# A change to a kernel

A Trainium2 kernel in raw Bass for eight cores. Each change is traced through the code before it is run; then its result is given, and at the end why.

## The inputs

From the reference program:

~~~python
kernel_name = 'mk_recurrent_d1_jaxref_2048_3717c6'
~~~

The reference program's inputs, by name, type and shape, before any split over the cores:

~~~text
L0_attn_x: float32 [4, 4096, 2048]
L0_attn_nu_log: float32 [256]
L0_attn_theta_log: float32 [256]
L0_attn_B_re: float32 [256, 2048]
L0_attn_B_im: float32 [256, 2048]
L0_attn_C_re: float32 [2048, 256]
L0_attn_C_im: float32 [2048, 256]
L0_attn_D: float32 [2048]
L0_ffn_w_router: float32 [2048]
L0_ffn_b_router: float32 []
L0_ffn_norm1_w: float32 [2048]
L0_ffn_wv: float32 [2048, 2048]
L0_ffn_bv: float32 [2048]
L0_ffn_wo: float32 [2048, 2048]
L0_ffn_norm2_w: float32 [2048]
L0_ffn_w_gate: float32 [2048, 5632]
L0_ffn_w_up: float32 [2048, 5632]
L0_ffn_w_down: float32 [5632, 2048]
~~~

## The kernel

This version passes the check below. Parts that the changes do not touch are left out, as marked.

~~~python
import numpy as np
import contextlib
import concourse.bass as bass
import concourse.mybir as mybir
from concourse.bass_utils import run_bass_kernel_spmd
F32 = mybir.dt.float32
BF16 = mybir.dt.bfloat16
U8 = mybir.dt.uint8
AL = mybir.AluOpType
AF = mybir.ActivationFunctionType
D = 2048
NK = 16
T = 2048
TS = 1024
NSUB = 2
FFC = 44
NG = 2
NR = 5
NWT = 32 + 2 * FFC + 3 * NK
L = 512
NCH = T // L
INV_D = float(np.float32(1.0 / D))
TWOPI = float(np.float32(2 * np.pi))
PI = float(np.pi)
C_NU, C_TH, C_MAG, C_COS, C_SIN = 0, 2, 4, 6, 8
C_S1, C_S2 = 10, 12
C_SW = 14
C_GR, C_GIM = 16, 18
C_BS = 20
C_T1, C_GAM = 24, 26
C_WR, C_WI = 28, 30
STARTS = [4, 7, 10, 12, 14, 16, 19, 21]
def stream_tile(w):
    if w < 64:
        return w % 32
    return 32 + (w - 64) % (NWT - 32)
def w_p3(s, e):
    return 32 * s + e
def w_p4(s, d):
    return 32 * s + NK + d
def w_p5(s, j):
    return 64 + (NWT - 32) * s + 2 * j
def w_p6(s, d):
    return 64 + (NWT - 32) * s + 2 * FFC + 3 * d
def unit_bank(u):
    return [0, 1, 2, 3, 6, 4, 5][u % 7] if u < 32 else (u - 32) % 6
def unit_ahead(u):
    return max(w for w in range(u) if unit_bank(w) == unit_bank(u))
DVE_CAST = [2, 5, 8, 11, 14]
NCA = NK - len(DVE_CAST)
def act_casts(k):
    return k + 1 - dve_casts(k)
def dve_casts(k):
    return len([t for t in DVE_CAST if t <= k])
def gu_pair(s, n):
    return n % 3 if s == 0 else (n + 2) % 4
def dn_bank(d):
    return 4 if d % 2 == 0 else 0
def xh_no(s, d):
    if s == 0:
        return d if d < 8 else None
    return None if 4 <= d < 10 else 8 + d if d < 4 else 2 + d
def hsq_no(s, d):
    return NK + NK * s + d
def st_tiles(e):
    return [e] if e < 4 else [2 * e - 4, 2 * e - 3] if e < 10 else []
def nb_tiles(j):
    return range(0) if j < 1 or j > 10 else range(4 * j - 4, 4 * j) if j < 3 else range(3 * j - 1, 3 * j + 2)
R_START = 24
def u_units(c):
    return 2 * c
def build_nc():
    nc = bass.Bass("TRN2", target_bir_lowering=False)
    xT = nc.dram_tensor("xT", [D, T], F32, kind="ExternalInput")
    xNB = nc.dram_tensor("xNB", [D, T], F32, kind="ExternalInput")
    xTok = nc.dram_tensor("xTok", [TS, D], F32, kind="ExternalInput")
    xNBTok = nc.dram_tensor("xNBTok", [T, D], F32, kind="ExternalInput")
    wst = nc.dram_tensor("wst", [NWT, 128, 2048], F32, kind="ExternalInput")
    Bcat = nc.dram_tensor("Bcat", [128, NK * 512], F32, kind="ExternalInput")
    vparams = nc.dram_tensor("vparams", [128, 64], F32, kind="ExternalInput")
    router_w = nc.dram_tensor("router_w", [128, 16], F32, kind="ExternalInput")
    lru_in = nc.dram_tensor("lru_in", [128, 4], F32, kind="ExternalInput")
    brouter = nc.dram_tensor("brouter", [128, 1], F32, kind="ExternalInput")
    cmask = nc.dram_tensor("cmask", [128, 1], F32, kind="ExternalInput")
    out_d = nc.dram_tensor("out", [D, T], F32, kind="ExternalOutput")
    hsp = nc.dram_tensor("hspill", [D, T], F32)
    rowsp = nc.dram_tensor("rowspill", [3, TS], F32)
    nbrow = nc.dram_tensor("nbrow", [2 * NCH, L], F32)
    m_bc = nc.alloc_sbuf_tensor("m_bc", [128, T], F32)
    r_bc = nc.alloc_sbuf_tensor("r_bc", [128, T], F32)
    rr1_bc = nc.alloc_sbuf_tensor("rr1_bc", [128, T], F32)
    mask_bc = nc.alloc_sbuf_tensor("mask_bc", [128, T], U8)
    Hbf = nc.alloc_sbuf_tensor("Hbf", [128, 4 * T], BF16)
    vp = nc.alloc_sbuf_tensor("vp", [128, 64], F32)
    small = nc.alloc_sbuf_tensor("small", [128, 32], F32)
    ones_f = nc.alloc_sbuf_tensor("ones_f", [128, 128], F32)
    ones_bf = nc.alloc_sbuf_tensor("ones_bf", [128, 128], BF16)
    negones_bf = nc.alloc_sbuf_tensor("negones_bf", [128, 1], BF16)
    cmask_sb = nc.alloc_sbuf_tensor("cmask_sb", [128, 1], F32)
    br_sb = nc.alloc_sbuf_tensor("br_sb", [128, 1], F32)
    sw_sb = nc.alloc_sbuf_tensor("sw_sb", [128, 16], F32)
    tm = nc.alloc_sbuf_tensor("tm", [128, 80], F32)
    sw_t = nc.alloc_sbuf_tensor("sw_t", [128, 16], F32)
    arena = nc.alloc_sbuf_tensor("arena", [128, 164 * 256], F32)
    arena_bf = arena.ap().bitcast(BF16)
    def arF(off_kb, cols):
        return arena[:, off_kb * 256:off_kb * 256 + cols]
    def arB(off_kb, cols):
        return arena_bf[:, off_kb * 512:off_kb * 512 + cols]
    ps = [nc.alloc_psum_tensor("ps%d" % i, [128, 512], F32) for i in range(8)]
# ... lines 111 to 140 left out
    nbst = arF(22, 12 * 32)
    nbtm = [tm[:, 8 * c:8 * c + 8] for c in range(NCH)]
    st1, mv1 = arF(104, 12 * NK), arF(108, 16)
    nbm, nbr = arF(136, L), arF(138, L)
    xc_buf = [0, 1, 0, 1, 0, 0, 0, 0]
    xc_use = [1, 1, 2, 2, 3, 4, 5, 6]
    es = contextlib.ExitStack()
    def sem(name):
        return es.enter_context(nc.semaphore(name))
    vp_in = sem("vp_in")
    small_in = sem("small_in")
    x0_in = [sem("x0_in%d" % i) for i in range(NK)]
    xl_in = [sem("xl_in%d" % i) for i in range(6)]
    rt_in = [sem("rt_in0"), sem("rt_in1")]
# ... lines 155 to 157 left out
    h6_in = [sem("h6_in0"), sem("h6_in1")]
    w_in = [sem("w_in%d" % i) for i in range(NR)]
    b_in = sem("b_in")
    xc_in = [[sem("xc_in%d%d" % (b, i)) for i in range(4)] for b in range(2)]
# ... lines 162 to 173 left out
    sm_mm = sem("sm_mm")
    m_rdy = sem("m_rdy")
    row_cp = sem("row_cp")
    tm_var = sem("tm_var")
    tm_root = sem("tm_root")
    w1_set = sem("w1_set")
    c_mm = sem("c_mm")
    c_rd = sem("c_rd")
    var_rdy = sem("var_rdy")
    rr_dve = sem("rr_dve")
# ... lines 184 to 197 left out
    hsq_rdy = sem("hsq_rdy")
    hsq_mm = sem("hsq_mm")
    rms_dve = sem("rms_dve")
    rms_rdy = sem("rms_rdy")
# ... lines 202 to 206 left out
    nb_acc = sem("nb_acc")
    nrow_out = sem("nrow_out")
    nb_in = sem("nb_in")
    nb_free = sem("nb_free")
    u_mm = sem("u_mm")
    u_ev = sem("u_ev")
    nb_var = sem("nb_var")
    nb_root = sem("nb_root")
    h_made = sem("h_made")
    g_mm = sem("g_mm")
# ... lines 217 to 224 left out
    def smc(c, w=1):
        return small[:, c:c + w]
    def o_tile(s, d):
        if xh_no(s, d) is None:
            return x0[d] if s == 0 else xl[(2 * NK + d - 4) % 6]
        return xh[xh_no(s, d) % 4]
    def spill_sem(s, d):
        if xh_no(s, d) is None:
            return (spilled_x0, 128) if s == 0 else (spilled_xl[d - 4], 16)
        return spilled[xh_no(s, d) % 4], 16 * (xh_no(s, d) // 4 + 1)
    def tensor(E):
        def weights(w):
            E.wait_ge(w_in[w % NR], 16 * (w // NR + 1))
            return ring[w % NR]
        def square_sum(n, bank, first, last):
            E.wait_ge(hsq_rdy, n + 1)
            for q in range(2):
                mm = E.matmul(ps[bank + q][:, :], ones_bf[:, :], hsq[n % 2][:, q * 512:(q + 1) * 512],
                              start=first, stop=last)
            mm.then_inc(hsq_mm, 1)
        def x_sum():
            E.wait_ge(acc_rdy, 1)
            for q in range(2):
                E.matmul(ps[6 + q][:, :], ones_f[:, :], accS[:, q * 512:(q + 1) * 512],
                         start=True, stop=True).then_inc(sm_mm, 1)
        def u_pair(c, pr):
            buf = xc[xc_buf[c]]
            E.wait_ge(u_ev, u_units(c) + pr)
            for i in range(2):
                for k in range(NK):
                    if i == 0 and k % 4 == 0:
                        E.wait_ge(xc_in[xc_buf[c]][k // 4], 16 * xc_use[c])
                    p = k * 512 + (pr + 2 * i) * 128
                    mm = E.matmul(ps[6 + i][:, :], bcat[:, p:p + 128], buf[:, k * L:(k + 1) * L],
                                  start=k == 0, stop=k == NK - 1)
            mm.then_inc(u_mm, 1)
        def b_sums():
            E.wait_ge(b_in, 16)
            for pl in range(4):
                for k in range(NK):
                    p = k * 512 + pl * 128
                    mm = E.matmul(ps[6][:, pl:pl + 1], bcat[:, p:p + 128], negones_bf[:, :],
                                  start=k == 0, stop=k == NK - 1)
            mm.then_inc(bs_mm, 1)
        def c_sum(e, wt):
            for k in range(NK):
                mm = E.matmul(ps[7][:, 2 * e:2 * e + 2], wt[:, k * 128:(k + 1) * 128], w1n[:, 2 * k:2 * k + 2],
                              start=k == 0, stop=k == NK - 1)
            mm.then_inc(c_mm, 1)
        E.wait_ge(ones_set, 1)
        E.wait_ge(w1_set, 1)
        first = [weights(w_p3(0, e)) for e in range(2)]
        for e in range(2):
            c_sum(e, first[e])
        for k in range(NK):
            if k in DVE_CAST:
                E.wait_ge(h1_dve, dve_casts(k))
            else:
                E.wait_ge(h1_rdy, act_casts(k))
            for u in range(4):
                mm = E.matmul(ps[unit_bank(u)][:, :], first[u // 2][:, k * 128:(k + 1) * 128],
                              h1_pl[k][:, u % 2 * 512:(u % 2 + 1) * 512], start=k == 0, stop=k == NK - 1)
                if k == NK - 1:
                    mm.then_inc(p_mm, 1)
            square_sum(k, 4, k == 0, k == NK - 1)
        E.wait_ge(c_rd, 2)
        x_sum()
        for s in range(NSUB):
            for e in range(2 if s == 0 else 0, NK):
                wt = weights(w_p3(s, e))
                if s == 0:
                    if e == 2:
                        E.wait_ge(m_rdy, 1)
                    E.wait_ge(c_rd, e)
                    c_sum(e, wt)
                for q in range(2):
                    u = 64 * s + 2 * e + q
                    if u in (5, 6):
                        E.wait_ge(var_rdy, u - 4)
                    elif u >= 7:
                        E.wait_ge(p_ev, unit_ahead(u) + 1)
                    for k in range(NK):
                        if s == 1 and e == 0 and q == 0:
                            E.wait_ge(h1_rdy, NCA + k + 1)
                        mm = E.matmul(ps[unit_bank(u)][:, :], wt[:, k * 128:(k + 1) * 128],
                                      h1_pl[k][:, q * 512:(q + 1) * 512], start=k == 0, stop=k == NK - 1)
                    mm.then_inc(p_mm, 1)
                if s == 1 and e < 2:
                    square_sum(hsq_no(0, NK - 2 + e), 6, False, e == 1)
            for d in range(NK):
                wt = weights(w_p4(s, d))
                for q in range(2):
                    u = 64 * s + 32 + 2 * d + q
                    E.wait_ge(p_ev, unit_ahead(u) + 1)
                    for e in range(NK):
                        if d == 0:
                            E.wait_ge(v_rdy, 32 * s + 2 * e + q + 1)
                        mm = E.matmul(ps[unit_bank(u)][:, :], wt[:, e * 128:(e + 1) * 128],
                                      v_pl[e][:, q * 512:(q + 1) * 512], start=e == 0, stop=e == NK - 1)
                    mm.then_inc(p_mm, 1)
                if d >= 2:
                    if d == 2 and s == 0:
                        E.wait_ge(p_ev, 32)
                    elif d == 2:
                        E.wait_ge(rms_dve, 1)
                    square_sum(hsq_no(s, d - 2), 6, d == 2, False)
        for s in range(NSUB):
            for j in range(FFC):
                wg = weights(w_p5(s, j))
                if j == 0:
                    E.wait_ge(h2_rdy, NK * (s + 1))
# ... lines 336 to 352 left out
                if s == 0 and j == 0:
                    square_sum(hsq_no(1, NK - 2), 6, False, False)
                    square_sum(hsq_no(1, NK - 1), 6, False, True)
                if s == 0 and j == 2:
                    E.wait_ge(rms_dve, 2)
                    b_sums()
                if s == 0 and j == STARTS[0]:
                    E.wait_ge(bs_ev, 1)
                if s == 0 and j - 1 in STARTS:
                    u_pair(STARTS.index(j - 1), 1)
                if s == 0 and j == R_START:
                    E.wait_ge(u_ev, u_units(2 * NCH))
                    E.wait_ge(w_sum, 1)
                    E.matmul(ps[6][:, 0:1], ones_f[:, :], sw_t[:, 0:1], start=True, stop=True).then_inc(s2_mm, 1)
                if s == 0 and j - R_START - NK in (0, 1):
# ... lines 368 to 373 left out
                    mm.then_inc(r_mm, 1)
                wu = weights(w_p5(s, j) + 1)
                for q in range(2):
                    bank = 2 * gu_pair(s, 2 * j + q) + 1
# ... lines 378 to 380 left out
                    mm.then_inc(up_mm, 1)
                if s == 0 and j in STARTS:
                    u_pair(STARTS.index(j), 0)
            for d in range(NK):
                b0 = dn_bank(d)
                for q in range(2):
# ... lines 387 to 392 left out
                    if s == 0 and d == 0:
                        E.wait_ge(u_ev, u_units(2 * NCH))
                    for t in range(3):
                        wd = weights(w_p6(s, d) + t)
# ... lines 397 to 411 left out
    def vector(E):
        def decay_part(step):
            E.wait_ge(act_set, [1, 2, 4, 5][step])
            if step == 0:
                E.tensor_single_scalar(smc(C_S2, 2), smc(C_S2, 2), 0.0, AL.max)
                E.drain()
                E.tensor_tensor(smc(C_MAG, 2), smc(C_S2, 2), smc(C_S1, 2), AL.add).then_inc(dve_set, 1)
            elif step == 1:
                E.tensor_tensor(smc(C_GAM, 2), smc(C_MAG, 2), smc(C_MAG, 2), AL.mult)
                E.drain()
                E.tensor_scalar(smc(C_GAM, 2), smc(C_GAM, 2), -1.0, 1.0, AL.mult, AL.add)
                E.drain()
                E.tensor_single_scalar(smc(C_GAM, 2), smc(C_GAM, 2), 0.0, AL.max).then_inc(dve_set, 1)
            elif step == 2:
                for i in range(8):
                    E.tensor_single_scalar(smc(C_S2, 2), smc(C_S1, 2), PI, AL.is_gt)
                    E.drain()
                    E.scalar_tensor_tensor(smc(C_S1, 2), smc(C_S2, 2), -TWOPI, smc(C_S1, 2), AL.mult, AL.add)
                    E.drain()
                E.sem_inc(dve_set, 1)
            else:
                E.tensor_tensor(smc(C_COS, 2), smc(C_S2, 2), smc(C_S2, 2), AL.mult)
                E.drain()
                E.tensor_scalar(smc(C_COS, 2), smc(C_COS, 2), -2.0, 1.0, AL.mult, AL.add)
                E.drain()
        def mean_of_first():
            for q in range(2):
                cc = q * 512
                E.wait_ge(sm_mm, q + 1)
                mm = E.tensor_single_scalar(m_bc[:, cc:cc + 512], ps[6 + q][:, :], INV_D, AL.mult)
            mm.then_inc(m_rdy, 1)
            E.drain()
        def norms_of_first():
            for q in range(2):
                cs = slice(q * 512, (q + 1) * 512)
                E.tensor_tensor(rowQ[:, cs], m_bc[:, cs], m_bc[:, cs], AL.mult)
                E.drain()
                if q == 0:
                    E.wait_ge(hsq_mm, NK)
                E.scalar_tensor_tensor(r_bc[:, cs], ps[4 + q][:, :], INV_D, rowQ[:, cs],
                                       AL.mult, AL.subtract).then_inc(var_rdy, 1)
                E.drain()
                E.tensor_scalar(rr1_bc[:, cs], r_bc[:, cs], 1.0 + 1e-6, 1e-11, AL.mult, AL.add)
                E.drain()
                E.reciprocal(rr1_bc[:, cs], rr1_bc[:, cs]).then_inc(rr_dve, 1)
        def scale_of_first():
            for q in range(2):
                cs = slice(q * 512, (q + 1) * 512)
                E.tensor_single_scalar(r_bc[:, cs], r_bc[:, cs], 1e-5, AL.add)
            E.drain()
            for q in range(2):
                cs = slice(q * 512, (q + 1) * 512)
                E.reciprocal(r_bc[:, cs], r_bc[:, cs]).then_inc(r_dve, 1)
        def c_read(e):
            E.wait_ge(c_mm, max(e + 1, 2))
            E.tensor_copy(cpair, ps[7][:, 2 * e:2 * e + 2]).then_inc(c_rd, 1)
            E.drain()
            E.tensor_tensor(negc[:, e:e + 1], cpair[:, 0:1], cpair[:, 1:2], AL.add)
            E.drain()
        var, t0, rv = tm[:, 24:32], tm[:, 32:40], tm[:, 48:56]
        rc, rc2 = tm[:, 56:64], tm[:, 64:72]
        def token_var():
            for i in range(8):
                E.bn_aggr(mv1[:, 2 * i:2 * i + 2], st1[:, 24 * i:24 * i + 24])
            E.drain()
            E.tensor_copy(tm[:, 72:80], mv1[:, 0:16:2])
            E.tensor_copy(var, mv1[:, 1:16:2])
            E.drain()
            E.tensor_single_scalar(t0, var, 1e-5, AL.add)
            E.drain()
            E.reciprocal(rc, t0)
            E.drain()
            E.tensor_tensor(rv, var, rc, AL.mult)
            E.drain()
            E.tensor_single_scalar(rv, rv, 1e-6, AL.add)
            E.drain()
            E.reciprocal(t0, rv)
            E.drain()
            E.tensor_tensor(rc2, t0, rc, AL.mult).then_inc(tm_var, 1)
        def router_acc(t):
            k, acc = t % NK, xh[2 + t // NK]
            E.wait_ge(rt_in[t % 2], 16 * (t // 2 + 1))
            if k == 0:
                E.tensor_single_scalar(acc, xh[t % 2], sw_sb[:, 0:1], AL.mult).then_inc(rt_acc, 1)
            else:
                E.scalar_tensor_tensor(acc, xh[t % 2], sw_sb[:, k:k + 1], acc, AL.mult, AL.add).then_inc(rt_acc, 1)
            E.drain()
# ... lines 499 to 512 left out
        def h1_sub(k):
            n = NK + k
            E.wait_ge(xl_in[n % 6], 16 * (n // 6 + 1))
            E.tensor_tensor(xl[n % 6], xl[n % 6], m_bc[:, TS:2 * TS], AL.subtract).then_inc(xl_sub, 1)
        def rms_of(s):
            E.wait_ge(hsq_mm, hsq_no(s, NK))
            for q in range(2):
                E.tensor_scalar(rms2[s][:, q * 512:(q + 1) * 512], ps[6 + q][:, :], INV_D, 1e-6, AL.mult, AL.add)
            E.drain()
            E.reciprocal(rms2[s][:, 0:512], rms2[s][:, 0:512])
            E.reciprocal(rms2[s][:, 512:1024], rms2[s][:, 512:1024])
            E.drain().then_inc(rms_dve, 1)
        def h2_scale(s, i):
            if s == 1:
                E.wait_ge(hr_in[2], 16 * (i + 1))
                E.tensor_tensor(hr1, hr1, rms2[1], AL.mult).then_inc(h2_tt, 1)
                return
            buf = hr0[i % 2]
            src = x0[NK - 1 - i] if i < 8 else buf
            if i >= 8:
                E.wait_ge(hr_in[i % 2], 16 * ((i - 8) // 2 + 1))
            elif i >= 2:
                E.wait_ge(h2_rdy, i - 1)
            E.tensor_tensor(buf, src, rms2[0], AL.mult).then_inc(h2_tt, 1)
# ... lines 537 to 570 left out
        def chunk_turn():
            a, b, c, d = tab[:, re_end], tab[:, im_end], tab[:, re_one], tab[:, im_one]
            E.tensor_tensor(smc(C_WR, 2), a, c, AL.mult)
            E.tensor_tensor(smc(C_S1, 2), b, d, AL.mult)
            E.tensor_tensor(smc(C_WI, 2), a, d, AL.mult)
            E.tensor_tensor(smc(C_S2, 2), b, c, AL.mult)
            E.drain()
            E.tensor_tensor(smc(C_WR, 2), smc(C_WR, 2), smc(C_S1, 2), AL.subtract)
            E.tensor_tensor(smc(C_WI, 2), smc(C_WI, 2), smc(C_S2, 2), AL.add)
            E.drain()
            E.tensor_single_scalar(smc(C_WI, 2), smc(C_WI, 2), -1.0, AL.mult)
            E.drain()
        def token_sums(out, tile):
            E.bn_stats(out[:, 0:6], tile[:, 0:512])
            return E.bn_stats(out[:, 6:12], tile[:, 512:1024])
        def nb_var_of(c):
            E.drain()
            for i in range(4):
                E.bn_aggr(tm[:, 32 + 2 * i:34 + 2 * i], nbst[:, 96 * c + 24 * i:96 * c + 24 * i + 24])
            E.drain()
            E.tensor_copy(nbtm[c][:, 0:4], tm[:, 32:40:2])
            E.tensor_single_scalar(nbtm[c][:, 4:8], tm[:, 33:40:2], 1e-5, AL.add)
            E.drain()
            E.reciprocal(nbtm[c][:, 4:8], nbtm[c][:, 4:8])
            E.drain().then_inc(nb_var, 1)
        def u_out(c, g):
            E.wait_ge(u_mm, u_units(c) + g + 1)
            if c < NCH and g == 0:
                E.wait_ge(nb_in, 32 * (c + 1))
            cc = (c % NCH) * L
            mb, rb = (nbm, nbr) if c < NCH else (m_bc[:, cc:cc + L], r_bc[:, cc:cc + L])
            E.scalar_tensor_tensor(upl[2 * g], mb, smc(C_BS + 2 * g), ps[6][:, :], AL.mult, AL.add)
            E.scalar_tensor_tensor(upl[2 * g + 1], mb, smc(C_BS + 2 * g + 1), ps[7][:, :],
# ... lines 604 to 606 left out
            mm = E.tensor_tensor(upl[2 * g + 1], upl[2 * g + 1], rb, AL.mult)
            if c < NCH and g == 1:
                mm.then_inc(nb_free, 1)
            E.drain()
        def turn(g):
            ur, ui, cr, ci = upl[2 * g], upl[2 * g + 1], cpl[2 * g], cpl[2 * g + 1]
            E.tensor_tensor(pT[0], ur, Rre[g], AL.mult)
            E.tensor_tensor(cr, ui, Rim[g], AL.mult)
            E.tensor_tensor(pT[1], ur, Rim[g], AL.mult)
            E.tensor_tensor(ci, ui, Rre[g], AL.mult)
            E.drain()
            E.tensor_tensor(cr, pT[0], cr, AL.subtract)
            E.tensor_tensor(ci, pT[1], ci, AL.add)
            E.drain()
        def scan(c):
            for i in range(4):
                E.tensor_tensor_scan(upl[i], smc(C_MAG + i // 2).broadcast_to([128, L]), cpl[i],
                                     0.0 if c == 0 else smc((C_GR, C_GIM)[i % 2] + i // 2), AL.mult, AL.add)
            E.drain()
            if c == 2 * NCH - 1:
                return
            gr, gi = up_all[:, re_end], up_all[:, im_end]
# ... lines 629 to 635 left out
            E.drain()
            if c == NCH - 1:
                E.tensor_single_scalar(smc(C_GR, 2), smc(C_GR, 2), cmask_sb[:, 0:1], AL.mult)
                E.tensor_single_scalar(smc(C_GIM, 2), smc(C_GIM, 2), cmask_sb[:, 0:1], AL.mult)
                E.drain()
        def turn_back(c, g):
            gr, gi = upl[2 * g], upl[2 * g + 1]
            cc = (c % NCH) * L
            hr = Hbf[:, 2 * g * T + cc:2 * g * T + cc + L]
            hi = Hbf[:, (2 * g + 1) * T + cc:(2 * g + 1) * T + cc + L]
# ... lines 646 to 662 left out
        for k in range(NK):
            E.wait_ge(x0_in[k], 16)
            if k in DVE_CAST:
                E.tensor_single_scalar(h1_pl[k], x0[k], vp[:, 16 + k:17 + k], AL.mult).then_inc(h1_dve, 1)
# ... lines 667 to 674 left out
        for s in range(NSUB):
            c0 = s * TS
            for e in range(NK):
# ... lines 678 to 683 left out
                    u = 64 * s + 2 * e + q
                    cc = c0 + q * 512
                    E.wait_ge(p_mm, u + 1)
                    if n >= 2:
                        E.wait_ge(v_rdy, n - 1)
                    if s == 0:
                        E.scalar_tensor_tensor(t5[q], m_bc[:, cc:cc + 512], negc[:, e:e + 1],
                                               ps[unit_bank(u)][:, :], AL.mult, AL.add)
                        E.drain()
                        if e == 0:
                            E.wait_ge(rr_rdy, q + 1)
                        E.tensor_tensor(t5[q], t5[q], rr1_bc[:, cc:cc + 512], AL.mult).then_inc(p_ev, 1)
                    else:
                        E.tensor_tensor(t5[q], ps[unit_bank(u)][:, :], rr1_bc[:, cc:cc + 512],
                                        AL.mult).then_inc(p_ev, 1)
                if s == 0:
                    for t in st_tiles(e):
                        E.wait_ge(xl_in[t % 6], 16 * (t // 6 + 1))
                        token_sums(st1[:, 12 * t:12 * t + 12], xl[t % 6]).then_inc(st_acc, 1)
                    if e == 10:
                        E.drain()
                        token_var()
                    if e == 4:
                        scale_of_first()
                    if e in (6, 8, 10, 12):
                        decay_part(e // 2 - 3)
                if s == 1 and e == 2:
                    rms_of(0)
                    E.wait_ge(rms_rdy, 1)
                if s == 1 and e >= 4:
                    h2_scale(0, e - 4)
                if s == 1 and e >= 3:
                    for t in range(2 * (e - 3), 2 * (e - 2)) if e < 6 else [e]:
                        table_level(t)
            for d in range(NK):
                u = 64 * s + 32 + 2 * d
                if s == 0 and d == 1:
                    E.wait_ge(bc_in, 16)
                xt = o_tile(s, d)
                n = xh_no(s, d)
                if s == 0 and d == 0:
                    E.wait_ge(r_rdy, 2)
                if n is not None:
                    E.wait_ge(xh_in[n % 4], 16 * (n // 4 + 1))
                elif s == 1:
# ... lines 729 to 746 left out
        for s in range(NSUB):
            c0 = s * TS
            for j in range(FFC):
# ... lines 750 to 752 left out
                for q in range(2):
# ... lines 754 to 756 left out
                    E.tensor_tensor(ff_pl[j][:, q * 512:(q + 1) * 512], t5[q],
                                    ps[2 * gu_pair(s, 2 * j + q) + 1][:, :], AL.mult).then_inc(ff_rdy, 1)
                    if s == 0 and q == 0 and j - 1 in STARTS:
                        turn(1)
                    if s == 0 and q == 0 and j - 2 in STARTS[NCH:]:
                        turn_back(STARTS.index(j - 2), 0)
                if s == 0 and j == 0:
                    rms_of(1)
                if s == 0 and j == 2:
# ... lines 766 to 768 left out
                    E.drain().then_inc(bs_ev, 1)
                if s == 0 and j - 1 in STARTS:
                    scan(STARTS.index(j - 1))
                if s == 0 and j - 2 in STARTS[NCH:]:
                    turn_back(STARTS.index(j - 2), 1)
                    if j - 2 == STARTS[-1]:
                        E.sem_inc(h_made, 1)
                if s == 0 and j == R_START - 1:
# ... lines 777 to 791 left out
                for n in nb_tiles(j) if s == 0 else []:
                    E.wait_ge(nbt_in[n % 2], 16 * (n // 2 + 1))
                    token_sums(nbst[:, 12 * n:12 * n + 12], nbt[n % 2]).then_inc(nb_acc, 1)
                    if n % 8 == 7:
                        nb_var_of(n // 8)
                if s == 0 and j in STARTS:
                    u_out(STARTS.index(j), 0)
                    turn(0)
                    u_out(STARTS.index(j), 1)
            for d in range(NK):
                b0 = dn_bank(d)
# ... lines 803 to 834 left out
    def scalar(E):
        def decay_part(step):
            if step == 0:
                E.activation(smc(C_S1, 2), smc(C_NU, 2), AF.Abs)
                E.drain()
                E.activation(smc(C_S1, 2), smc(C_S1, 2), AF.Exp, bias=0.0, scale=-1.0)
                E.drain()
                E.activation(smc(C_S1, 2), smc(C_S1, 2), AF.Ln, bias=1.0, scale=1.0)
                E.copy(smc(C_S2, 2), smc(C_NU, 2))
                E.drain().then_inc(act_set, 1)
            elif step == 1:
                E.wait_ge(dve_set, 1)
                E.activation(smc(C_MAG, 2), smc(C_MAG, 2), AF.Exp, bias=0.0, scale=1.0)
                E.drain()
                E.activation(smc(C_MAG, 2), smc(C_MAG, 2), AF.Exp, bias=0.0, scale=-1.0).then_inc(act_set, 1)
                E.activation(smc(C_TH, 2), smc(C_TH, 2), AF.Exp, bias=0.0, scale=1.0)
                E.drain()
            elif step == 2:
                E.wait_ge(dve_set, 2)
                E.activation(smc(C_GAM, 2), smc(C_GAM, 2), AF.Sqrt, bias=0.0, scale=1.0).then_inc(act_set, 1)
                E.copy(smc(C_S1, 2), smc(C_TH, 2)).then_inc(act_set, 1)
            else:
                E.wait_ge(dve_set, 3)
                E.activation(smc(C_SIN, 2), smc(C_S1, 2), AF.Sin, bias=0.0, scale=1.0)
                E.activation(smc(C_S2, 2), smc(C_S1, 2), AF.Sin, bias=0.0, scale=0.5)
                E.drain().then_inc(act_set, 1)
        def square(n, src):
            if n >= 2:
                E.wait_ge(hsq_mm, n - 1)
            E.activation(hsq[n % 2], src, AF.Square, bias=0.0, scale=1.0).then_inc(hsq_rdy, 1)
        def rows_out(row, bank):
            E.copy(row[0:1, 0:512], ps[bank][0:1, :])
            E.copy(row[0:1, 512:1024], ps[bank + 1][0:1, :]).then_inc(row_cp, 1)
        def token_root():
            E.wait_ge(tm_var, 1)
            E.activation(tm[:, 56:72], tm[:, 56:72], AF.Sqrt, bias=0.0, scale=1.0).then_inc(tm_root, 1)
        def h1_scale(s, k):
            if s == 1:
                E.wait_ge(xl_sub, k + 1)
                E.wait_ge(p_mm, 32)
            E.activation(h1_pl[k], x0[k] if s == 0 else xl[(NK + k) % 6], AF.Identity, bias=0.0,
                         scale=vp[:, 16 + k:16 + k + 1]).then_inc(h1_rdy, 1)
        def hr_load(s, i):
            if s == 0:
                k = NK - 1 - i
                E.wait_ge(*spill_sem(0, k))
                E.wait_ge(h2_rdy, i - 1)
                E.dma_start(out=hr0[i % 2], in_=hsp[k * 128:(k + 1) * 128, 0:TS]).then_inc(hr_in[i % 2], 16)
            else:
                E.wait_ge(*spill_sem(1, i))
                E.wait_ge(h2_rdy, NK + i)
                E.dma_start(out=hr1, in_=hsp[i * 128:(i + 1) * 128, TS:2 * TS]).then_inc(hr_in[2], 16)
        def h2_cast(s, i):
            n = NK * s + i
            k = NK - 1 - i if s == 0 else i
            if s == 0 and i == 0:
                E.wait_ge(spilled_x0, 128)
            E.wait_ge(h2_tt, n + 1)
            E.activation(h2_pl[k], hr0[i % 2] if s == 0 else hr1, AF.Identity, bias=0.0,
                         scale=vp[:, 32 + k:32 + k + 1]).then_inc(h2_rdy, 1)
        E.wait_ge(vp_in, 16)
        for k in range(NK):
            E.wait_ge(x0_in[k], 16)
            if k not in DVE_CAST:
                h1_scale(0, k)
            square(k, x0[k])
        for q in range(2):
            cs = slice(q * 512, (q + 1) * 512)
            E.wait_ge(rr_dve, q + 1)
            E.activation(rr1_bc[:, cs], rr1_bc[:, cs], AF.Sqrt, bias=0.0, scale=1.0).then_inc(rr_rdy, 1)
        for s in range(NSUB):
            for e in range(NK):
                for q in range(2):
                    u = 64 * s + 2 * e + q
                    E.wait_ge(p_ev, u + 1)
                    E.activation(v_pl[e][:, q * 512:(q + 1) * 512], t5[q], AF.Identity,
                                 bias=vp[:, 48 + e:48 + e + 1], scale=1.0).then_inc(v_rdy, 1)
                if s == 0:
                    if e == 10:
                        token_root()
                    if e == 5:
                        for q in range(2):
                            cs = slice(q * 512, (q + 1) * 512)
                            E.wait_ge(r_dve, q + 1)
                            E.activation(r_bc[:, cs], r_bc[:, cs], AF.Sqrt, bias=0.0, scale=1.0).then_inc(r_rdy, 1)
                        E.wait_ge(small_in, 64)
                    if e in (6, 8, 10, 12):
                        decay_part(e // 2 - 3)
                if s == 1 and e == 2:
                    E.wait_ge(rms_dve, 1)
                    E.activation(rms2[0], rms2[0], AF.Sqrt, bias=0.0, scale=1.0).then_inc(rms_rdy, 1)
                if s == 1 and e >= 4:
                    h2_cast(0, e - 4)
                    if e >= 10:
                        hr_load(0, e - 2)
            for d in range(NK):
                E.wait_ge(p_ev, 64 * s + 32 + 2 * d + 2)
                square(hsq_no(s, d), o_tile(s, d))
                if s == 0 and d >= 1:
                    h1_scale(1, d - 1)
                    if d == NK - 1:
                        h1_scale(1, d)
                if s == 1 and d < 4:
                    h2_cast(0, 12 + d)
                    if d < 2:
                        hr_load(0, 14 + d)
        for s in range(NSUB):
            for j in range(FFC):
                for q in range(2):
                    n = 2 * FFC * s + 2 * j + q
                    E.wait_ge(g_mm, n + 1)
                    if j >= 1:
                        E.wait_ge(ff_rdy, n - 1)
                    elif s == 1:
                        E.wait_ge(ep_done, 31 + q)
                    E.activation(t5[q], ps[2 * gu_pair(s, 2 * j + q)][:, :], AF.Silu, bias=0.0,
                                 scale=1.0).then_inc(silu_rdy, 1)
                if s == 0 and j == 0:
                    E.wait_ge(rms_dve, 2)
                    E.activation(rms2[1], rms2[1], AF.Sqrt, bias=0.0, scale=1.0).then_inc(rms_rdy, 1)
                for n in nb_tiles(j) if s == 0 else []:
                    if n % 8 == 7:
                        rt = nbtm[n // 8][:, 4:8]
                        E.wait_ge(nb_var, n // 8 + 1)
                        E.activation(rt, rt, AF.Sqrt, bias=0.0, scale=1.0).then_inc(nb_root, 1)
            if s == 0:
                hr_load(1, 0)
            for d in range(NK):
                if s == 0 and d >= 1 and d <= 8:
                    h2_cast(1, 2 * (d - 1))
                    hr_load(1, 2 * (d - 1) + 1)
                for q in range(2):
                    E.wait_ge(sel_rdy, 32 * s + 2 * d + q + 1)
                    E.activation(gx[q], gx[q], AF.Silu, bias=0.0, scale=1.0).then_inc(g_rdy, 1)
                if s == 0 and d >= 1 and d <= 8:
                    h2_cast(1, 2 * (d - 1) + 1)
                    if d < 8:
                        hr_load(1, 2 * d)
    def sync(E):
        def rows_of(t, k, s):
            return t[k * 128:(k + 1) * 128, s * TS:(s + 1) * TS]
        def xl_load(n):
            if n >= NK + 6:
                E.wait_ge(h1_rdy, NCA + n - 5 - NK)
            elif n >= 6:
                E.wait_ge(st_acc, n - 5)
            elif n >= 2:
                E.wait_ge(h1_rdy, act_casts(NK - 1))
                E.wait_ge(h1_dve, dve_casts(NK - 1))
                E.wait_ge(hsq_rdy, NK)
                E.wait_ge(acc_rdy, 1)
            if n < NK:
                src = xTok.ap().rearrange("(p j) d -> p j d", j=8)[:, n // 2, n % 2 * 1024:(n % 2 + 1) * 1024]
            else:
                src = rows_of(xT, n % NK if n < 2 * NK else n - 2 * NK + 4, 1)
            E.dma_start(out=xl[n % 6], in_=src).then_inc(xl_in[n % 6], 16)
        def xh_load(s, d):
            n = xh_no(s, d)
            if n >= 4:
                prev = [(t, k) for t in range(2) for k in range(NK) if xh_no(t, k) == n - 4][0]
                E.wait_ge(spilled[n % 4], 16 * (n // 4))
                E.wait_ge(hsq_rdy, hsq_no(*prev) + 1)
            E.dma_start(out=xh[n % 4], in_=rows_of(xT, d, s)).then_inc(xh_in[n % 4], 16)
        def to_rows():
            E.wait_ge(tm_root, 1)
            for i in range(3):
                E.dma_start(out=rowsp[i].rearrange("(p j) -> p j", j=8),
                            in_=tm[:, 56 + 8 * i:64 + 8 * i]).then_inc(row_out, 16)
            E.wait_ge(row_out, 48)
            E.dma_start(out=m_bc[:, TS:2 * TS], in_=rowsp[2:3, :].broadcast_to([128, TS])).then_inc(bc_in, 16)
            E.wait_ge(bc_in, 16)
            E.dma_start(out=rr1_bc[:, TS:2 * TS], in_=rowsp[1:2, :].broadcast_to([128, TS])).then_inc(bc_in, 16)
            E.dma_start(out=r_bc[:, TS:2 * TS], in_=rowsp[0:1, :].broadcast_to([128, TS])).then_inc(bc_in, 16)
        E.dma_start(out=vp[:, :], in_=vparams.ap()).then_inc(vp_in, 16)
        for k in range(NK):
            E.dma_start(out=x0[k], in_=rows_of(xT, k, 0)).then_inc(x0_in[k], 16)
        for n in range(2):
            xl_load(n)
        E.dma_start(out=small[:, 0:4], in_=lru_in.ap()).then_inc(small_in, 16)
        E.dma_start(out=sw_sb[:, :], in_=router_w.ap()).then_inc(small_in, 16)
        E.dma_start(out=br_sb[:, :], in_=brouter.ap()).then_inc(small_in, 16)
        E.dma_start(out=cmask_sb[:, :], in_=cmask.ap()).then_inc(small_in, 16)
        for d in range(3):
            xh_load(0, d)
        for n in range(2, NK + 6):
            xl_load(n)
        to_rows()
        for s in range(NSUB):
            for d in range(NK):
                if s == 0 and d < 5:
                    xh_load(0, d + 3)
                elif s == 0 and d < 8:
                    xh_load(1, d - 5)
                elif s == 1 and d == 0:
                    xh_load(1, 3)
                elif s == 1 and (2 <= d < 6 or 11 <= d < 13):
                    xh_load(1, d + 8 if d < 6 else d + 3)
                if s == 1 or d < 8:
                    E.wait_ge(p_ev, 64 * s + 32 + 2 * d + 2)
                    E.dma_start(out=rows_of(hsp, d, s), in_=o_tile(s, d)).then_inc(spill_sem(s, d)[0], 16)
                if s == 0 and 1 <= d < NK - 5:
                    xl_load(NK + d + 5)
            if s == 0:
                E.wait_ge(p_ev, 64)
                for d in range(NK - 1, 7, -1):
                    E.dma_start(out=rows_of(hsp, d, s), in_=x0[d]).then_inc(spilled_x0, 16)
                for n in range(2 * NK, 2 * NK + 6):
                    xl_load(n)
        def nb_to_rows(c):
            E.wait_ge(nb_root, c + 1)
            for i in range(2):
                E.dma_start(out=nbrow[2 * c + i].rearrange("(p j) -> p j", j=4),
                            in_=nbtm[c][:, 4 * i:4 * i + 4]).then_inc(nrow_out, 16)
        def nb_to_all(c):
            E.wait_ge(nrow_out, 32 * (c + 1))
            if c >= 1:
                E.wait_ge(nb_free, c)
            for i, to in enumerate((nbm, nbr)):
                E.dma_start(out=to, in_=nbrow[2 * c + i:2 * c + i + 1, :].broadcast_to([128, L])).then_inc(nb_in, 16)
        def x6_load(s, d):
            if NK * s + d >= 2:
                E.wait_ge(ep_done, 2 * (NK * s + d - 2) + 2)
            E.dma_start(out=xh[d % 2], in_=rows_of(xT, d, s)).then_inc(x6_in[d % 2], 16)
        def h6_load(s, d):
            n = NK * s + d
            if n >= 2:
                E.wait_ge(stored[d % 2], 16 * (n // 2))
            E.dma_start(out=xh[2 + d % 2], in_=rows_of(hsp, d, s)).then_inc(h6_in[d % 2], 16)
        E.wait_ge(p_mm, 128)
        E.wait_ge(hsq_mm, hsq_no(1, NK))
        for n in range(8 * NCH):
            if n >= 2:
                E.wait_ge(nb_acc, n - 1)
            E.dma_start(out=nbt[n % 2], in_=xNBTok[n // 8 * L:(n // 8 + 1) * L, :].rearrange(
                "(p j) d -> p j d", j=4)[:, n % 8 // 2, n % 2 * 1024:(n % 2 + 1) * 1024]).then_inc(nbt_in[n % 2], 16)
            if n % 8 == 1 and n > 8:
                nb_to_rows(n // 8 - 1)
            if n % 8 == 4 and n > 8:
                nb_to_all(n // 8 - 1)
        nb_to_rows(NCH - 1)
        nb_to_all(NCH - 1)
        E.wait_ge(u_mm, u_units(2 * NCH))
        for d in range(NK):
            E.wait_ge(*spill_sem(0, d))
            E.wait_ge(*spill_sem(1, d))
        for t in range(2 * NK):
            if t >= 2:
                E.wait_ge(rt_acc, t - 1)
            E.dma_start(out=xh[t % 2], in_=rows_of(xT, t % NK, t // NK)).then_inc(rt_in[t % 2], 16)
        E.wait_ge(rt_acc, 2 * NK)
        E.wait_ge(r_mm, 2)
        for n in range(2):
            x6_load(0, n)
            h6_load(0, n)
        for n in range(2 * NK):
            s, d = n // NK, n % NK
            E.wait_ge(ep_done, 2 * n + 2)
            E.dma_start(out=rows_of(out_d, d, s), in_=xh[2 + d % 2]).then_inc(stored[d % 2], 16)
            if n + 2 < 2 * NK:
                x6_load((n + 2) // NK, (n + 2) % NK)
# ... lines 1095 to 1097 left out
    def gpsimd(E):
        def b_load():
            E.wait_ge(p_mm, 96)
            E.dma_start(out=bcat, in_=Bcat.ap()).then_inc(b_in, 16)
        def chunk_load(c):
            buf = xc[xc_buf[c]].rearrange("p (k t) -> p k t", k=NK)
            src = (xNB if c < NCH else xT).ap().rearrange("(k p) t -> p k t", p=128)
            if c == 0:
                for d in range(12, 16):
                    E.wait_ge(*spill_sem(1, d))
                E.wait_ge(hsq_rdy, hsq_no(1, NK))
            elif c == 1:
                E.wait_ge(h2_rdy, NK)
                E.wait_ge(hsq_rdy, hsq_no(1, NK))
                for d in range(4, 10):
                    E.wait_ge(*spill_sem(1, d))
            elif c < 5:
                E.wait_ge(u_mm, u_units(c - 1))
            else:
                E.wait_ge(u_mm, u_units(c))
            cc = (c % NCH) * L
            for i in range(4):
                E.dma_start(out=buf[:, 4 * i:4 * i + 4, :],
                            in_=src[:, 4 * i:4 * i + 4, cc:cc + L]).then_inc(xc_in[xc_buf[c]][i], 16)
        for w in range(64 + 2 * (NWT - 32)):
            if 2 <= w < NR:
                E.wait_ge(x0_in[4 * w - 1], 16)
            if w >= NR:
                used = w - NR
                i = (used - 64) % (NWT - 32)
                s = (used - 64) // (NWT - 32)
                if used < 64:
                    E.wait_ge(p_mm, 2 * used + 2)
                elif i < 2 * FFC:
                    E.wait_ge(up_mm if i % 2 else g_mm, 2 * (FFC * s + i // 2) + 2)
                else:
                    d, t = (i - 2 * FFC) // 3, (i - 2 * FFC) % 3
                    E.wait_ge(dn_mm, 6 * (NK * s + d) + 3 + t + 1)
                if used == w_p4(1, 14):
                    b_load()
                if used == w_p5(0, 0):
                    chunk_load(0)
                if used == w_p5(0, 2):
                    chunk_load(1)
                for c in range(2, 2 * NCH):
                    if used == w_p5(0, STARTS[c - 2 if c < 5 else c - 1] + 1) + 1:
                        chunk_load(c)
            E.dma_start(out=ring[w % NR], in_=wst[stream_tile(w)]).then_inc(w_in[w % NR], 16)
    with nc.Block() as block:
        block.tensor(tensor)
        block.vector(vector)
        block.scalar(scalar)
        block.sync(sync)
        block.gpsimd(gpsimd)
    es.close()
    return nc
_CACHE = {}
def _pack_inputs(inputs):
    f32 = np.float32
    x = np.asarray(inputs["L0_attn_x"], f32)
    wv = np.asarray(inputs["L0_ffn_wv"], f32)
    wo = np.asarray(inputs["L0_ffn_wo"], f32)
# ... lines 1160 to 1178 left out
    def col16(v):
        return np.ascontiguousarray(np.asarray(v, f32).reshape(NK, 128).T)
# ... lines 1181 to 1204 left out
def kernel(**inputs):
    in_maps = _pack_inputs(inputs)
    if "nc" not in _CACHE:
        _CACHE["nc"] = build_nc()
    nc = _CACHE["nc"]
    res = run_bass_kernel_spmd(nc, in_maps, core_ids=list(range(8)))
    out = np.empty((4, 4096, D), np.float32)
    for c in range(8):
        b, half = c // 2, c % 2
        out[b, half * T:(half + 1) * T, :] = res.results[c]["out"].T
    return out
~~~

## The check

Each version is built for the chip and then run in the instruction-level simulator with its race detector on. The run must end, and the outputs must be finite and agree with the reference within bounds. A version can fail by a data race, a semaphore race, a deadlock, NaN or inf, wrong values, a read of memory that it has not written, or a refusal by the build. The simulator fills memory that was never written with NaN and refuses most reads of bytes that still belong to an earlier tile.

## Change 1, to the kernel above

~~~diff
--- before.py
+++ after.py
@@ -29,7 +29,7 @@
 C_BS = 20
 C_T1, C_GAM = 24, 26
 C_WR, C_WI = 28, 30
-STARTS = [4, 7, 10, 12, 14, 16, 19, 21]
+STARTS = [5, 8, 10, 12, 14, 16, 19, 21]
 def stream_tile(w):
     if w < 64:
         return w % 32
@@ -63,9 +63,10 @@
 def hsq_no(s, d):
     return NK + NK * s + d
 def st_tiles(e):
-    return [e] if e < 4 else [2 * e - 4, 2 * e - 3] if e < 10 else []
+    return [] if e < 3 or e > 12 else [e - 3] if e < 7 else [2 * e - 10, 2 * e - 9]
+NB_TILES = [0, 3, 3, 3, 4, 1, 2, 5, 3, 3, 5]
 def nb_tiles(j):
-    return range(0) if j < 1 or j > 10 else range(4 * j - 4, 4 * j) if j < 3 else range(3 * j - 1, 3 * j + 2)
+    return range(sum(NB_TILES[:j]), sum(NB_TILES[:j + 1]))
 R_START = 24
 def u_units(c):
     return 2 * c
@@ -292,11 +293,8 @@
         for s in range(NSUB):
             for e in range(2 if s == 0 else 0, NK):
                 wt = weights(w_p3(s, e))
-                if s == 0:
-                    if e == 2:
-                        E.wait_ge(m_rdy, 1)
-                    E.wait_ge(c_rd, e)
-                    c_sum(e, wt)
+                if s == 0 and e == 2:
+                    E.wait_ge(m_rdy, 1)
                 for q in range(2):
                     u = 64 * s + 2 * e + q
                     if u in (5, 6):
@@ -309,6 +307,10 @@
                         mm = E.matmul(ps[unit_bank(u)][:, :], wt[:, k * 128:(k + 1) * 128],
                                       h1_pl[k][:, q * 512:(q + 1) * 512], start=k == 0, stop=k == NK - 1)
                     mm.then_inc(p_mm, 1)
+                    if s == 0 and q == 0:
+                        if e >= 4:
+                            E.wait_ge(c_rd, e)
+                        c_sum(e, wt)
                 if s == 1 and e < 2:
                     square_sum(hsq_no(0, NK - 2 + e), 6, False, e == 1)
             for d in range(NK):
@@ -463,7 +465,7 @@
                 cs = slice(q * 512, (q + 1) * 512)
                 E.reciprocal(r_bc[:, cs], r_bc[:, cs]).then_inc(r_dve, 1)
         def c_read(e):
-            E.wait_ge(c_mm, max(e + 1, 2))
+            E.wait_ge(c_mm, 2 if e < 2 else max(e + 1, 4))
             E.tensor_copy(cpair, ps[7][:, 2 * e:2 * e + 2]).then_inc(c_rd, 1)
             E.drain()
             E.tensor_tensor(negc[:, e:e + 1], cpair[:, 0:1], cpair[:, 1:2], AL.add)
@@ -700,13 +702,13 @@
                     for t in st_tiles(e):
                         E.wait_ge(xl_in[t % 6], 16 * (t // 6 + 1))
                         token_sums(st1[:, 12 * t:12 * t + 12], xl[t % 6]).then_inc(st_acc, 1)
-                    if e == 10:
+                    if e in (4, 6, 8, 10):
+                        decay_part(e // 2 - 2)
+                    if e == 13:
+                        scale_of_first()
+                    if e == 13:
                         E.drain()
                         token_var()
-                    if e == 4:
-                        scale_of_first()
-                    if e in (6, 8, 10, 12):
-                        decay_part(e // 2 - 3)
                 if s == 1 and e == 2:
                     rms_of(0)
                     E.wait_ge(rms_rdy, 1)
@@ -874,6 +876,19 @@
                 E.wait_ge(p_mm, 32)
             E.activation(h1_pl[k], x0[k] if s == 0 else xl[(NK + k) % 6], AF.Identity, bias=0.0,
                          scale=vp[:, 16 + k:16 + k + 1]).then_inc(h1_rdy, 1)
+        def nb_to_rows(c):
+            E.wait_ge(nb_root, c + 1)
+            for i in range(2):
+                E.dma_start(out=nbrow[2 * c + i].rearrange("(p j) -> p j", j=4),
+                            in_=nbtm[c][:, 4 * i:4 * i + 4]).then_inc(nrow_out, 16)
+        def nb_to_all(c):
+            E.wait_ge(nrow_out, 32 * (c + 1))
+            if c == 0:
+                E.wait_ge(hsq_mm, hsq_no(1, NK))
+            else:
+                E.wait_ge(nb_free, c)
+            for i, to in enumerate((nbm, nbr)):
+                E.dma_start(out=to, in_=nbrow[2 * c + i:2 * c + i + 1, :].broadcast_to([128, L])).then_inc(nb_in, 16)
         def hr_load(s, i):
             if s == 0:
                 k = NK - 1 - i
@@ -910,16 +925,17 @@
                     E.activation(v_pl[e][:, q * 512:(q + 1) * 512], t5[q], AF.Identity,
                                  bias=vp[:, 48 + e:48 + e + 1], scale=1.0).then_inc(v_rdy, 1)
                 if s == 0:
-                    if e == 10:
+                    if e == 4:
+                        E.wait_ge(small_in, 64)
+                    if e in (4, 6, 8, 10):
+                        decay_part(e // 2 - 2)
+                    if e == 13:
                         token_root()
-                    if e == 5:
+                    if e == 14:
                         for q in range(2):
                             cs = slice(q * 512, (q + 1) * 512)
                             E.wait_ge(r_dve, q + 1)
                             E.activation(r_bc[:, cs], r_bc[:, cs], AF.Sqrt, bias=0.0, scale=1.0).then_inc(r_rdy, 1)
-                        E.wait_ge(small_in, 64)
-                    if e in (6, 8, 10, 12):
-                        decay_part(e // 2 - 3)
                 if s == 1 and e == 2:
                     E.wait_ge(rms_dve, 1)
                     E.activation(rms2[0], rms2[0], AF.Sqrt, bias=0.0, scale=1.0).then_inc(rms_rdy, 1)
@@ -952,11 +968,14 @@
                 if s == 0 and j == 0:
                     E.wait_ge(rms_dve, 2)
                     E.activation(rms2[1], rms2[1], AF.Sqrt, bias=0.0, scale=1.0).then_inc(rms_rdy, 1)
+                if s == 0 and j in STARTS[:NCH]:
+                    nb_to_all(STARTS.index(j))
                 for n in nb_tiles(j) if s == 0 else []:
                     if n % 8 == 7:
                         rt = nbtm[n // 8][:, 4:8]
                         E.wait_ge(nb_var, n // 8 + 1)
                         E.activation(rt, rt, AF.Sqrt, bias=0.0, scale=1.0).then_inc(nb_root, 1)
+                        nb_to_rows(n // 8)
             if s == 0:
                 hr_load(1, 0)
             for d in range(NK):
@@ -1008,16 +1027,18 @@
         E.dma_start(out=vp[:, :], in_=vparams.ap()).then_inc(vp_in, 16)
         for k in range(NK):
             E.dma_start(out=x0[k], in_=rows_of(xT, k, 0)).then_inc(x0_in[k], 16)
+        E.wait_ge(w_in[3], 16)
         for n in range(2):
             xl_load(n)
         E.dma_start(out=small[:, 0:4], in_=lru_in.ap()).then_inc(small_in, 16)
         E.dma_start(out=sw_sb[:, :], in_=router_w.ap()).then_inc(small_in, 16)
         E.dma_start(out=br_sb[:, :], in_=brouter.ap()).then_inc(small_in, 16)
         E.dma_start(out=cmask_sb[:, :], in_=cmask.ap()).then_inc(small_in, 16)
-        for d in range(3):
-            xh_load(0, d)
+        E.wait_ge(w_in[4], 16)
         for n in range(2, NK + 6):
             xl_load(n)
+            if 12 <= n < 15:
+                xh_load(0, n - 12)
         to_rows()
         for s in range(NSUB):
             for d in range(NK):
@@ -1040,17 +1061,6 @@
                     E.dma_start(out=rows_of(hsp, d, s), in_=x0[d]).then_inc(spilled_x0, 16)
                 for n in range(2 * NK, 2 * NK + 6):
                     xl_load(n)
-        def nb_to_rows(c):
-            E.wait_ge(nb_root, c + 1)
-            for i in range(2):
-                E.dma_start(out=nbrow[2 * c + i].rearrange("(p j) -> p j", j=4),
-                            in_=nbtm[c][:, 4 * i:4 * i + 4]).then_inc(nrow_out, 16)
-        def nb_to_all(c):
-            E.wait_ge(nrow_out, 32 * (c + 1))
-            if c >= 1:
-                E.wait_ge(nb_free, c)
-            for i, to in enumerate((nbm, nbr)):
-                E.dma_start(out=to, in_=nbrow[2 * c + i:2 * c + i + 1, :].broadcast_to([128, L])).then_inc(nb_in, 16)
         def x6_load(s, d):
             if NK * s + d >= 2:
                 E.wait_ge(ep_done, 2 * (NK * s + d - 2) + 2)
@@ -1061,18 +1071,11 @@
                 E.wait_ge(stored[d % 2], 16 * (n // 2))
             E.dma_start(out=xh[2 + d % 2], in_=rows_of(hsp, d, s)).then_inc(h6_in[d % 2], 16)
         E.wait_ge(p_mm, 128)
-        E.wait_ge(hsq_mm, hsq_no(1, NK))
         for n in range(8 * NCH):
             if n >= 2:
                 E.wait_ge(nb_acc, n - 1)
             E.dma_start(out=nbt[n % 2], in_=xNBTok[n // 8 * L:(n // 8 + 1) * L, :].rearrange(
                 "(p j) d -> p j d", j=4)[:, n % 8 // 2, n % 2 * 1024:(n % 2 + 1) * 1024]).then_inc(nbt_in[n % 2], 16)
-            if n % 8 == 1 and n > 8:
-                nb_to_rows(n // 8 - 1)
-            if n % 8 == 4 and n > 8:
-                nb_to_all(n // 8 - 1)
-        nb_to_rows(NCH - 1)
-        nb_to_all(NCH - 1)
         E.wait_ge(u_mm, u_units(2 * NCH))
         for d in range(NK):
             E.wait_ge(*spill_sem(0, d))
@@ -1121,7 +1124,7 @@
                             in_=src[:, 4 * i:4 * i + 4, cc:cc + L]).then_inc(xc_in[xc_buf[c]][i], 16)
         for w in range(64 + 2 * (NWT - 32)):
             if 2 <= w < NR:
-                E.wait_ge(x0_in[4 * w - 1], 16)
+                E.wait_ge(x0_in[[7, 11, 14][w - 2]], 16)
             if w >= NR:
                 used = w - NR
                 i = (used - 64) % (NWT - 32)
@@ -1135,9 +1138,9 @@
                     E.wait_ge(dn_mm, 6 * (NK * s + d) + 3 + t + 1)
                 if used == w_p4(1, 14):
                     b_load()
-                if used == w_p5(0, 0):
+                if used == w_p5(0, 1):
                     chunk_load(0)
-                if used == w_p5(0, 2):
+                if used == w_p5(0, 4):
                     chunk_load(1)
                 for c in range(2, 2 * NCH):
                     if used == w_p5(0, STARTS[c - 2 if c < 5 else c - 1] + 1) + 1:
~~~

### Trace

1. Hunks in order.
 - STARTS[0] and STARTS[1] go from 4, 7 to 5, 8. `st_tiles` becomes one tile for e = 3..6 and two for e = 7..12. NB_TILES replaces the `nb_tiles` formula.
 - TensorE: `c_sum(e)` moves behind the q = 0 unit, and `c_rd` is waited on only for e >= 4. This touches ps[7], c_mm, c_rd.
 - `c_read` waits for `2 if e < 2 else max(e + 1, 4)`.
 - VectorE and ScalarE: decay_part moves to e = 4, 6, 8, 10; scale_of_first and token_var to e = 13; token_root to 13; the r_bc root to 14.
 - nb_to_rows and nb_to_all move from sync to scalar (nbrow, nbm, nbr, nrow_out, nb_in).
 - sync: waits on w_in[3] and w_in[4], xh_load interleaved at n = 12..14, one hsq_mm wait dropped.
 - gpsimd: early weight waits use x0_in 7, 11, 14; chunk_load(0) and (1) come later.

2. Tile counts. st_tiles: e = 3..6 gives 0..3; e = 7 gives 4, 5; e = 12 gives 14, 15. That is 16 tiles in order, and token_var at e = 13 follows them with a drain. NB_TILES sums to 0+3+3+3+4+1+2+5+3+3+5 = 32. Running sums by end of j: 0, 3, 6, 9, 13, 14, 16, 21, 24, 27, 32. For j >= 11 both slices sum to 32, so the range is empty. Tiles 7, 15, 23, 31 fall at j = 3, 6, 8, 10.

3. Does the nb chain meet STARTS = 5, 8, 10, 12? nb_to_all(0) at j = 5 needs rows of c = 0, issued at j = 3. nb_to_all(1) at j = 8 needs the rows issued at j = 6. nb_to_all(2) at j = 10 is issued before the nb loop of j = 10; rows for c = 2 came at j = 8. nb_to_all(3) at j = 12 has rows from j = 10. Each is earlier in ScalarE's own order.

4. nb_free waits. nb_to_all(1) at j = 8 needs nb_free >= 1, set by u_out(0, 1) on VectorE at the end of j = 5. At j = 10, nb_free >= 2 comes from j = 8; at j = 12, 3 comes from j = 10. VectorE at j = 8 waits for nb_in >= 64, issued by ScalarE after both Silus of j = 8, whose ff_rdy waits concern older work. ScalarE at j = 8 then waits nb_var 3 for tile 23. VectorE runs its nb tiles before u_out in the same j, so no circle forms.

5. nrow_out and nb_in: can different increments meet a wait? nb_to_rows(1) is issued at j = 6, after nb_to_all(0) at j = 5 waited nrow_out >= 32. nb_to_rows(2) at the end of j = 8 follows the nrow_out >= 64 wait at j = 8. nb_to_rows(3) at the end of j = 10 follows nb_to_all(2)'s wait for 96 at j = 10. Each threshold equals the full total issued so far. On nb_in, nb_to_all(c) waits for nb_free c, which follows u_out's nb_in wait. Both are sound.

6. nbm and nbr at 136–140 KiB: the c = 0 write waits `hsq_mm >= hsq_no(1, NK)` = 48, the wait that sync had at the block's head. It was there before all nbt loads as well, and that copy is gone; `E.wait_ge(p_mm, 128)` remains. Does nbt overlay hsq, or does nbst? nbst sits at 22 KiB. The nbt address is in the omitted lines 111–140. p_mm 128 finishes all projection units; hsq 46 and 47 are squared by TensorE after j = 0's gate matmuls. Moving the hsq_mm wait to exactly the nbm/nbr write suggests that these lie on hsq, but the nbt placement is not visible.

7. First use of nb tiles: VectorE's token_sums now start at j = 1, after rms_of(1), which waits for hsq_mm 48 at j = 0. VectorE's writes to nbst therefore keep that order; only the sync DMAs into nbt run earlier. Other possible old readers of nbt are v_pl, covered by p_mm 128, and o_tile, covered by the spills.

8. PSUM of c_sum. c_sum(2) now follows unit u = 4 (e = 2, q = 0), and the wait on c_rd for e = 2 and 3 is gone. Before, `E.wait_ge(c_rd, 2)` precedes x_sum, and x_sum writes ps[6] and ps[7]. mean_of_first reads ps[7] and sets m_rdy, which e = 2 awaits. So bank 7 is free at c_sum(2). unit_bank(u) for u < 32 ranges over 0..6, hence bank 7 belongs to c_sum alone.

9. c_sum(3) starts with no c_rd wait, while c_read(2) could read ps[7]. c_read(2) waits for c_mm >= 4, so it runs after c_sum(3) has completed. c_sum(4) waits c_rd >= 4, that is, the reads of 2 and 3 done. c_read(3) waits 4, and c_sum(4) cannot start before it is read. c_read(4) waits 5; c_sum(5) waits c_rd 5. No PE write meets a VectorE read in bank 7. c_sum(e)'s `start` clears bits for the bank, yet each column group is complete, and data remain.

10. Deadlock question. VectorE's c_read(2) needs c_sum(3), which follows unit 6 (e = 3, q = 0). Units 4..6: bank sequence [0,1,2,3,6,4,5]. u = 4 uses bank 6 after m_rdy; u = 5 waits var_rdy 1, u = 6 waits var_rdy 2. Those come from norms_of_first, whose place lies in left-out lines 667–674, before the s loop beginning at line 675. Units 5 and 6 wait on no p_ev. So c_sum(3) needs nothing from e = 2's evictions: c_read(2) is met. u = 7 (bank 0) waits p_ev 1, which VectorE gives at e = 0.

11. General e: where does c_read(e) sit? In the omitted lines 678–683, presumably at the start of e or ahead of it. c_sum(4) follows unit 8, and waits c_rd 4, i.e. c_read(3). Unit 8 waits p_ev of unit 1; unit 7 that of unit 0. If c_read(3) happens at VectorE's e = 3, it needs p_mm for units 4 and 5, and c_sum(3), which follows unit 6; all are before. VectorE's c_read(4) waits c_mm 5, after unit 8: p_ev 2. c_read(5) needs c_sum(5) after unit 10 (p_ev of unit 3, and unit 9 of unit 2). All are earlier than e = 5. If c_read were taken at q = 0 of the same e, c_rd e for c_sum(e) comes from e − 1 on VectorE, needing units up to 2e − 1, already issued. It closes for a read at its own e.

12. If c_read were one e ahead, c_read(e + 1) before unit 2e: c_sum(e + 1) follows unit 2e + 2, needing p_ev 2e − 4. Still earlier.

13. Decay on VectorE and ScalarE at e = 4, 6, 8, 10. small_in 64 is waited at ScalarE e = 4, before decay_part(0). VectorE step 0 waits act_set 1, so ScalarE must finish v for e = 4, whose p_ev VectorE has signalled. ScalarE step 1 at e = 6 waits dve_set 1, given by VectorE at e = 4. The steps remain paired. Small loads happen after x-tile loads of n < 2, needing w_in[3]; no cycle with e = 4.

14. sync's new waits. `E.wait_ge(w_in[3], 16)`: ring slot 3 receives w = 3 once x0_in[11] lands, then w = 8 after p_mm 8. Unit 7 (p_mm 8) needs VectorE's p_ev 1, far later than xl tile 0 use, but can the wait be met by a later increment as well? It is >= 16, with w = 3 the first and sole increment able to reach 16, since w = 8 waits `p_mm >= 2*used + 2` = 8 with used = 3, whose matmuls waited w_in[3]. Likewise slot 4 with x0_in[14].

15. The x0 waits of gpsimd come from sync's x0 loads, issued before those waits. No circle. The xl_load n >= 2 waits hsq_rdy 16, acc_rdy, h1 counts; n = 6 waits st_acc 1, at VectorE e = 3.

16. xh_load(0, 0) is now issued after xl_load(12), which needs st_acc 7. st_acc by e = 6 is 4, by e = 7 is 6, by e = 8 is 8. So xh_load is done by e = 8 to 9; xl_load(21) waits st_acc 16, at e = 12. VectorE at e = 12 needs xl_in for 14, 15: loads waiting st_acc 9 and 10, given at e = 9. At e = 8, tiles 6 and 7 wait for loads needing st_acc 1 and 2. No circle. xh at its place needs x0-phase data finished: the xl loads 2..5 already waited the same.

17. xl_load(16..21) writes xT tiles into xl slots; h1_sub waits xl_in[n % 6] with n = 16. Its m_bc second half comes by to_rows, after tm_root at ScalarE e = 13; VectorE awaits bc_in 16 at d = 1. Fine. to_rows writes m_bc, rr1_bc, r_bc columns TS onward only.

18. r_bc first half: scale_of_first at e = 13 signals r_dve; ScalarE's root at e = 14 gives r_rdy, awaited at s = 0, d = 0 with 2. token_root at 13 waits tm_var, which VectorE issues after scale_of_first in e = 13. VectorE e = 14 waits v_rdy n − 1 of ScalarE's e = 13 work, before token_root. No circle. decay uses smc, token_var uses tm.

19. chunk_load(0) now when used = w_p5(0, 1) = 66, w = 71; chunk_load(1) when used = 68. i = 2 and 4 wait g_mm. chunk_load(0) waits spills and hsq_rdy 48; u_pair(0, 0) at j = 5 needs xc_in, weights there index 74 and 75. Gpsimd reaches w = 75 after chunk 1 at w = 73. chunk_load(1) waits h2_rdy 16 and s = 1 spills for d = 4..9, none dependent on j >= 5. c = 2 is issued at used = w_p5(0, 6) + 1 = 77, w = 82 for j = 9; it waits u_mm 2, from u_pair(0, 1) at j = 6. At j = 6 TensorE needs weights up to 77. c = 3 uses STARTS[1] + 1 = 9, used 83, u_mm 4 from j = 9. Its up matmul precedes that used count. u_pair(2) at j = 10 needs weights 84, 85; c = 2's load is earlier.

20. c = 4 at STARTS[2] + 1 = 11: used 87, waits u_mm 6 from j = 11. c = 5 at STARTS[4] + 1 = 15, unchanged. u_pair(c, 1) for j = 6 and 9 does not collide with pr = 0 for j = 10; turn(1) and scan at j = 9 precede u_out at j = 10. bs_ev is awaited at j = 5, after b_sums at j = 2.

21. Weighing. nb_to_rows uses tm columns that nb_var_of writes; ScalarE's DMA waits nb_root for its own activation's completion, closing the read. The riskiest access is nbt loading before hsq_mm 48, whose placement is unseen. The shift of that wait onto `if c == 0` for nbm and nbr is the visible cover. The second risk, bank 7, closes on `max(e + 1, 4)`. The forecast is a pass.

Verdict before the run: it passes the check (chance of passing: 77 in 100).

### Result

The version passed the check. It also gave the right result on a Trainium2 chip.

## Why change 1 passed

A near version failed with a semaphore race:

~~~text
SemaphoreRace: Activation (I-16609) waits for semaphore $207 nrow_out >= 64, which can be met by Activation (I-16590) (incremented it to 48), Activation (I-16591) (incremented it to 64) and also by Activation (I-16607) (incremented it to 80), Activation (I-16608) (incremented it to 96): on hardware the wait may pass after either.
~~~

From that version to this one:

~~~diff
--- before.py
+++ after.py
@@ -969,4 +969,6 @@
                     E.wait_ge(rms_dve, 2)
                     E.activation(rms2[1], rms2[1], AF.Sqrt, bias=0.0, scale=1.0).then_inc(rms_rdy, 1)
+                if s == 0 and j in STARTS[:NCH]:
+                    nb_to_all(STARTS.index(j))
                 for n in nb_tiles(j) if s == 0 else []:
                     if n % 8 == 7:
@@ -975,6 +977,4 @@
                         E.activation(rt, rt, AF.Sqrt, bias=0.0, scale=1.0).then_inc(nb_root, 1)
                         nb_to_rows(n // 8)
-                if s == 0 and j in STARTS[:NCH]:
-                    nb_to_all(STARTS.index(j))
             if s == 0:
                 hr_load(1, 0)
~~~

The easiest place to break was the order on ScalarE's queue of `nb_to_rows` and `nb_to_all`, which share `nrow_out`. From NB_TILES the last tiles of chunks 0 to 3 (7, 15, 23, 31) fall at j = 3, 6, 8, 10, while STARTS[:NCH] is 5, 8, 10, 12. So j = 8 holds both `nb_to_rows(2)` and `nb_to_all(1)`, and j = 10 holds `nb_to_rows(3)` and `nb_to_all(2)`. Here `nb_to_all(STARTS.index(j))` stands ahead of the nb loop. Its wait for 64 is therefore passed before chunk 2's two DMAs are issued, and its wait for 96 before chunk 3's. Each threshold `32 * (c + 1)` equals everything issued so far.

The near version had the call after the loop. At j = 8 the DMAs I-16607 and I-16608 (to 80 and 96) were issued before I-16609 waited for 64, so chunk 2's increments could stand in for chunk 1's (I-16590, I-16591). By the same count j = 10 would repeat it for 96 (not run). The rule is in the message. The Trainium skill's DMA page gives the ground: DMAs in flight on one semaphore can fill each other's count. In the starting kernel, sync called `nb_to_all` at `n % 8 == 4`, before the next chunk's rows.

The trace in hindsight. The forecast was right. Step 5 decided it, with step 3's order.

Step 14 is false: "far later than xl tile 0 use". `st_tiles(3)` is [0] and VectorE takes it after evicting units 6 and 7, so unit 7 comes first.

Step 19 is false: "chunk_load(1) when used = 68" and "chunk 1 at w = 73". `w_p5(0, 4)` is 72, so w = 77, after w = 75 (i = 8, still g_mm); it remains ahead of u_pair(1, 0) at j = 8.

Step 16 is false: "xh at its place needs x0-phase data finished". The starting kernel issued `xh_load(0, 0)` to `xh_load(0, 2)` ahead of those waits, and it passed.

Step 6 is false where hsq 46 and 47 "are squared by TensorE": ScalarE's `square` squares them and TensorE's `square_sum` adds them up. Step 7's "covered by the spills" has no wait behind it: sync waits for all the spills only after the nbt loads.

Step 11 is false: "needing units up to 2e−1". By c_read(3)'s wait for c_sum(3), behind unit 6, it is 2e−2.

Steps 6 and 7 (nbt placement), 10 and 11 (norms and c_read places) and 18 (n) rested on left-out lines; the result settles them for the simulator, and step 21's nbt doubt too.

To carry over. When DMA pairs on one counting semaphore move to another engine's queue, list each iteration's issues and waits in order, and check that every increment a wait's threshold does not count is ordered after that wait or after the increments it counts.
